# A change to a kernel

A Trainium2 kernel in Tile. Each change is traced through the code before it is run; then its result is given, and at the end why.

## The inputs

From the reference program:

~~~python
kernel_name = 'mk_gnn_ffn_d4_gnn_r8_32a928'
~~~

The reference program's inputs, by name, type and shape:

~~~text
x: float32 [256, 768]
src: int32 [4096]
dst: int32 [4096]
edge_type_3: int32 [4096]
L0_gnn_query_embs: float32 [8, 64, 768]
L0_gnn_W_rel1: float32 [3, 768, 768]
L0_gnn_W_root1: float32 [768, 768]
L0_gnn_b1: float32 [768]
L0_gnn_W_rel2: float32 [3, 768, 768]
L0_gnn_W_root2: float32 [768, 768]
L0_gnn_b2: float32 [768]
L0_gnn_Wg: float32 [768, 1536]
L0_gnn_bg: float32 [768]
L0_gnn_Wq: float32 [768, 1536]
L0_gnn_bq: float32 [768]
L0_ffn_g1: float32 [768]
L0_ffn_b1: float32 [768]
L0_ffn_g2: float32 [768]
L0_ffn_b2: float32 [768]
L0_ffn_Wr: float32 [768]
L0_ffn_br: float32 []
L0_ffn_Wq: float32 [768, 768]
L0_ffn_bq: float32 [768]
L0_ffn_Wk: float32 [768, 768]
L0_ffn_bk: float32 [768]
L0_ffn_Wv: float32 [768, 768]
L0_ffn_bv: float32 [768]
L0_ffn_Wo: float32 [768, 768]
L0_ffn_bo: float32 [768]
L0_ffn_Wm: float32 [768, 768]
L0_ffn_bm: float32 [768]
L0_ffn_W1: float32 [768, 384]
L0_ffn_bf1: float32 [384]
L0_ffn_W2: float32 [384, 768]
L0_ffn_bf2: float32 [768]
L1_gnn_W1: float32 [768, 1024]
L1_gnn_a_src1: float32 [4, 256]
L1_gnn_a_dst1: float32 [4, 256]
L1_gnn_b1: float32 [1024]
L1_gnn_g1: float32 [1024]
L1_gnn_be1: float32 [1024]
L1_gnn_Wr1: float32 [768, 1024]
L1_gnn_br1: float32 [1024]
L1_gnn_W2: float32 [1024, 768]
L1_gnn_a_src2: float32 [1, 768]
L1_gnn_a_dst2: float32 [1, 768]
L1_gnn_b2: float32 [768]
L1_gnn_g2: float32 [768]
L1_gnn_be2: float32 [768]
L1_gnn_Wr2: float32 [1024, 768]
L1_gnn_br2: float32 [768]
L1_ffn_Wr: float32 [8, 768]
L1_ffn_Wi: float32 [8, 384, 768]
L1_ffn_bi: float32 [8, 384]
L1_ffn_Wo: float32 [8, 768, 384]
L1_ffn_bo: float32 [8, 768]
L2_gnn_W1: float32 [1024, 768]
L2_gnn_att_src1: float32 [8, 128]
L2_gnn_att_dst1: float32 [8, 128]
L2_gnn_b1: float32 [1024]
L2_gnn_W2: float32 [768, 1024]
L2_gnn_att_src2: float32 [1, 768]
L2_gnn_att_dst2: float32 [1, 768]
L2_gnn_b2: float32 [768]
L2_ffn_gate_w: float32 [8, 768]
L2_ffn_gate_b: float32 [8]
L2_ffn_W1: float32 [8, 768, 768]
L2_ffn_B1: float32 [8, 768]
L2_ffn_W3: float32 [8, 768, 768]
L2_ffn_B3: float32 [8, 768]
L2_ffn_W2: float32 [8, 384, 768]
L2_ffn_B2: float32 [8, 768]
L2_ffn_Ws1: float32 [768, 768]
L2_ffn_Bs1: float32 [768]
L2_ffn_Ws3: float32 [768, 768]
L2_ffn_Bs3: float32 [768]
L2_ffn_Ws2: float32 [384, 768]
L2_ffn_Bs2: float32 [768]
L3_gnn_W: float32 [64, 64]
L3_gnn_attn_l: float32 [1, 12, 64]
L3_gnn_attn_r: float32 [1, 12, 64]
L3_gnn_W_res: float32 [64, 64]
L3_ffn_W_qkv: float32 [2304, 768]
L3_ffn_b_qkv: float32 [2304]
L3_ffn_W_gate: float32 [8, 768]
L3_ffn_b_gate: float32 [8]
L3_ffn_A: float32 [8, 16, 768]
L3_ffn_B_lora: float32 [8, 2304, 16]
L3_ffn_W_proj: float32 [768, 768]
L3_ffn_b_proj: float32 [768]
~~~

## The kernel

This version passes the check below. Parts that the changes do not touch are left out, as marked.

~~~python
from contextlib import ExitStack
import concourse.bass as bass
import concourse.tile as tile
from concourse import mybir
from concourse._compat import with_exitstack
from concourse.masks import make_identity
F32 = mybir.dt.float32
BF16 = mybir.dt.bfloat16
F16 = mybir.dt.float16
I32 = mybir.dt.int32
AF = mybir.ActivationFunctionType
OP = mybir.AluOpType
AX = mybir.AxisListType
SP = mybir.EngineType.SP
UNCHECKED = dict(skip_runtime_bounds_check_because="made on the chip within its bounds")
P = 128
N = 256
NC = 2
D = 768
KD = D // P
NE = 4096
NREL = 3
NB, LQ = 8, 64
RING, PIECE = 8, 3 * D
# ... lines 25 to 35 left out
COL_AT = {}
# ... lines 37 to 41 left out
SMALL_AT = {}
# ... lines 43 to 47 left out
def graph_ffn_stack_kernel(ctx: ExitStack, tc: tile.TileContext, a: dict, out: bass.AP):
    nc = tc.nc
    const = ctx.enter_context(tc.tile_pool(name="const", bufs=1))
    small = ctx.enter_context(tc.tile_pool(name="small", bufs=2))
    wpool = ctx.enter_context(tc.tile_pool(name="weights", bufs=RING))
# ... lines 53 to 57 left out
    def bank(name="ps"):
        turn[0] += 1
        return one_bank(("al", "sd", "al", "qy")[turn[0] % 4], name)
# ... lines 61 to 63 left out
    def acc2(name="acc"):
        return psacc.tile([P, 2, 512], F32, tag="acc", name=name)
    def st(shape, name, dtype=F32, bufs=2):
        return small.tile(shape, dtype, tag=name, name=name, bufs=bufs)
    def load_piece(pool, src, name, tag="w", bufs=None):
        kc, M = src.shape[0] // P, src.shape[1]
        t = pool.tile([P, PIECE], F32, tag=tag, name=name, bufs=bufs)[:, :kc * M].rearrange("p (c n) -> p c n", c=kc)
        nc.sync.dma_start(t, src.rearrange("(c p) n -> p c n", p=P))
        return t
# ... lines 73 to 77 left out
    pin = tc.keep_in_program_order
    def mm_t(ps, w, lo, xT, kcs, start=True, stop=True, fixed=False):
# ... lines 80 to 83 left out
    def mm_n(acc, w, xT, kcs, c, m, stop=True):
# ... lines 85 to 101 left out
        at = COL_AT[name] + i
# ... lines 103 to 106 left out
    ident = const.tile([P, P], F32, name="ident")
# ... lines 108 to 121 left out
    def norm(src, dst, d, c, g=None, b=None, spread=None):
# ... lines 123 to 129 left out
    def turn_chunk(src, dst, kcs, c, func=AF.Copy):
# ... lines 131 to 140 left out
        own = v[:, :, :, None].to_broadcast([P, NC, n, n])
# ... lines 142 to 147 left out
        mask = st([P, NC, n], name)
        nc.vector.tensor_scalar(mask, rank, float(k), None, op0=OP.is_lt)
        return mask
    def softmax8(v):
        m = st([P, NC], "sm_m")
        nc.vector.tensor_reduce(m, v, AX.X, OP.max)
        nc.vector.tensor_tensor(v, v, m[:, :, None].to_broadcast([P, NC, 8]), OP.subtract)
        nc.scalar.activation(v, v, AF.Exp)
    def normalize8(v):
        s = st([P, NC], "sm_s")
        nc.vector.tensor_reduce(s, v, AX.X, OP.add)
        nc.vector.reciprocal(s, s)
        nc.vector.tensor_tensor(v, v, s[:, :, None].to_broadcast([P, NC, 8]), OP.mult)
# ... lines 161 to 163 left out
        ps = bank("ps_router")
# ... lines 165 to 218 left out
    def gat(pool, xl, H, C, a2, cnt, neg, clamp, post, by_pair, ready=None, spread=None, fill=None):
# ... lines 220 to 222 left out
        wide = min(C, half)
        spreads, zs, rs, pts, tps, accs, due = {}, {}, {}, {}, {}, {}, []
# ... lines 225 to 268 left out
        def mix(h, d):
            if d not in accs:
                accs[d] = acc2("gat_acc")
            for lo in range(h * C, (h + w) * C, wide):
                i, at, j = lo // half, lo % half, lo // C - h
# ... lines 274 to 286 left out
        for t in range(-2, n + 3):
            now, due = due, []
# ... lines 289 to 308 left out
    def scaled(dst, acc, r, C, H, hs, d, plus):
# ... lines 310 to 313 left out
        for h in hs:
            i, at, s = h * C // half, h * C % half, slice(h * C, (h + 1) * C)
# ... lines 316 to 327 left out
    held = ctx.enter_context(tc.tile_pool(name="keep", bufs=1, space=bass.MemoryType.DRAM))
    def bias_store(pool, name, n, w):
        at, m = COL_AT[name], w * 8 * n
        ps = bank("ps_b")
        nc.tensor.transpose(ps[:m, :P], cols[:, at:at + m], ident)
        turned = pool.tile([m, P], F32, name=f"b_turned{n}")
# ... lines 334 to 337 left out
    def bias_load(pool, out, stored, n, w):
        full = pool.tile([72, w, n * P], F32, name=f"b_full{n}")
# ... lines 340 to 355 left out
    kept = held.tile([P, NC, N], F32, name="kept")
    dram = rel_ctx.enter_context(tc.tile_pool(name="dram", bufs=2, space=bass.MemoryType.DRAM))
    with tc.tile_pool(name="g0", bufs=1) as g0, tc.tile_pool(name="g0t", bufs=2) as g0t, \
            tc.tile_pool(name="g0s", bufs=3) as g0s, tc.tile_pool(name="g0w", bufs=5) as g0w:
# ... lines 360 to 364 left out
        xn = wtile("xn", (NC, D))
# ... lines 366 to 388 left out
        with tc.tile_pool(name="graph", bufs=1) as gp, tc.tile_pool(name="onehot", bufs=5) as oh:
# ... lines 390 to 401 left out
            accs = [acc2(f"cnt_acc{s}") for s in range(NC)]
            last = NE // P - 1
# ... lines 404 to 491 left out
        def node_terms(w, hT, c, i):
# ... lines 493 to 499 left out
            def place(parts):
                rows = dram.tile([P, 3, 384], BF16, tag="rows", name="hg_rows")
# ... lines 502 to 534 left out
        def blend(hT, qiT, nT, qy, c):
            cs = slice(c * P, (c + 1) * P)
            als = []
            def take():
                for i in range(2):
                    als.append(g0s.tile([P, 576], F32, tag="stg", name="al")[:, :384])
                    pin(nc.scalar.copy(als[i], al_ps[c][i]))
            first, gap = (3, 9) if c == 0 else (2, 1)
            later(1, take)
            for t in range(3):
                ks = slice(t * 2, t * 2 + 2)
                at = 256 if c == 0 or t != 1 else 0
# ... lines 547 to 561 left out
                def mix(th=th, old=old, new=new, sg=sg):
# ... lines 563 to 588 left out
        for layer in range(2):
# ... lines 590 to 593 left out
            gT = feature_tile("gT")
# ... lines 595 to 638 left out
            def total(b, f, g):
# ... lines 640 to 644 left out
            waiting, before = [], None
            for n, (b, f) in enumerate(units):
                q = qT[:, f, b * LQ:(b + 1) * LQ]
                if n % 3 == 2:
                    at = (n // 3) % 4 * LQ
# ... lines 650 to 652 left out
                if n % 3 != 2:
                    pin(nc.gpsimd.tensor_tensor(g, g, q[:, None, :].to_broadcast([P, NPB, LQ]), OP.mult))
                    waiting.append((b, f, g))
# ... lines 656 to 662 left out
                before = late[1]
# ... lines 664 to 667 left out
            hT, more = nT, []
            if layer == 0:
# ... lines 670 to 672 left out
                more = [(r, c, i) for c in range(NC) for r in range(NREL) for i in range(2)]
# ... lines 674 to 687 left out
    rows = ctx.enter_context(tc.tile_pool(name="rows", bufs=5))
    masks = ctx.enter_context(tc.tile_pool(name="masks", bufs=1))
# ... lines 690 to 692 left out
    cnt1 = masks.tile([P, NC, N], F32, name="cnt1")
    neg1 = masks.tile([P, NC, N], F32, name="neg1")
    def wide(name):
        return masks.tile([P, 2048], F32, tag="wide", name=name)
    def normed():
        return wide("xn")[:, :NC * D].rearrange("p (c d) -> p c d", c=NC)
    def row(name):
        src = a[name]
        t = rows.tile([P, 1024], F32, tag="row", name="row")[:, :src.shape[0]]
        nc.gpsimd.dma_start(t, src.partition_broadcast(P))
        return t
    with tc.tile_pool(name="f0", bufs=4) as f0, tc.tile_pool(name="f0t", bufs=5) as f0t, \
            tc.tile_pool(name="f0a", bufs=3) as f0a:
# ... lines 706 to 719 left out
        before = f0a.tile([P, NC, N], F32, name="before", bufs=1)
# ... lines 721 to 724 left out
        ps = bank("ps_score")[:, :N]
# ... lines 726 to 728 left out
        at = SMALL_AT["L0_ffn_br"]
        nc.scalar.activation(sc, ps, AF.Sigmoid, bias=smalls[:, at:at + 1])
        own = f0a.tile([P, NC], F32, name="own", bufs=1)
        mask = f0a.tile([P, NC], F32, name="mask", bufs=1)
# ... lines 733 to 744 left out
        nc.vector.tensor_scalar(keep, mask, top, None, op0=OP.is_ge)
        nc.vector.tensor_scalar(mask, mask, top, None, op0=OP.is_lt)
# ... lines 747 to 750 left out
        nc.vector.tensor_scalar(wcol, own, tot, None, op0=OP.mult)
        ps = bank("ps_pool")
# ... lines 753 to 787 left out
        bo = row("L0_ffn_bo")
# ... lines 789 to 798 left out
        accs = []
# ... lines 800 to 820 left out
        xn = normed()
# ... lines 822 to 826 left out
    def plan(tiles):
        base, room, jump, more = [0] * 8, [0] * 8, [0] * 8, []
        for u, parts in enumerate(tiles):
            at = u * P
            for r, first, n in parts:
                if first == 0:
                    base[r] = at
                assert base[r] + first == at
                room[r] += n
                at += n
        for r in range(8):
            if room[r] < min(N, 2 * N // (r + 1)):
                jump[r] = (len(tiles) + len(more)) * P - room[r] - base[r]
                more.append(r)
        return base, room, jump, more
    def ranked(pool, mask):
        def tmp(shape, name, dtype=F32):
            return pool.tile(shape, dtype, name=name)
        ps = bank("ps_pos")
        for c in range(NC):
            for q in range(c + 1):
                pin(nc.tensor.matmul(ps[:, c * 8:(c + 1) * 8], upper if q == c else ones, mask[:, q, :],
                                     start=q == 0, stop=q == c))
        for q in range(NC):
            pin(nc.tensor.matmul(ps[:, 16:24], ones, mask[:, q, :], start=q == 0, stop=q == NC - 1))
        known = tmp([P, 24], "known")
        nc.vector.tensor_copy(known, ps[:, :24])
        total = known[:, 16:24]
        gt, eq = tmp([P, 8, 8], "rank_gt"), tmp([P, 8, 8], "rank_eq")
        other = total[:, None, :].to_broadcast([P, 8, 8])
        own = total[:, :, None].to_broadcast([P, 8, 8])
        nc.vector.tensor_tensor(gt, other, own, OP.is_gt)
        nc.vector.tensor_tensor(eq, other, own, OP.is_equal)
        nc.vector.tensor_tensor(eq, eq, tri, OP.mult)
        nc.vector.tensor_tensor(gt, gt, eq, OP.add)
        rank = tmp([P, 8], "rank")
        nc.vector.tensor_reduce(rank, gt, AX.X, OP.add)
        is_r = tmp([P, 8, 8], "is_r")
        nc.vector.scalar_tensor_tensor(is_r, rank[:, None, :].to_broadcast([P, 8, 8]), float(P),
                                       by_128[:, :, None].to_broadcast([P, 8, 8]), op0=OP.mult, op1=OP.is_equal)
        nc.vector.tensor_tensor(gt, is_r, by_128[:, None, :].to_broadcast([P, 8, 8]), OP.mult)
        nc.vector.tensor_reduce(rank, gt, AX.X, OP.add)
        who = tmp([P, 8], "who", I32)
        nc.vector.tensor_scalar(who, rank, 1.0 / P, None, op0=OP.mult)
        return known[:, :16].rearrange("p (c e) -> p c e", c=NC), total, is_r, who
    def dispatch(pool, plan_t, mask, before, total, is_r):
        def tmp(shape, name, dtype=F32):
            return pool.tile(shape, dtype, name=name)
        q = tmp([P, 3, 8, 8], "of_rank")
        for i in range(3):
            nc.vector.tensor_tensor(q[:, i], is_r.rearrange("p r e -> p e r"),
# ... lines 878 to 883 stand in the diff
        nc.vector.tensor_tensor(v, v, jump, OP.mult)
        nc.vector.tensor_tensor(v, v, base, OP.add)
        nc.vector.tensor_tensor(v, v, before, OP.add)
        lo, hi = tmp([P, NC, 8], "row_lo"), tmp([P, NC, 8], "row_hi")
        nc.vector.scalar_tensor_tensor(lo, mask, -8192.0, v, op0=OP.mult, op1=OP.add)
        nc.vector.scalar_tensor_tensor(hi, mask, 8192.0, v, op0=OP.mult, op1=OP.add)
        ends = tmp([P, NC, 2], "row_ends")
        nc.vector.tensor_reduce(ends[:, :, 0], lo, AX.X, OP.min)
        nc.vector.tensor_reduce(ends[:, :, 1], hi, AX.X, OP.max)
# ... lines 893 to 919 stand in the diff
            for j in range(2):
                nc.vector.tensor_scalar(hot[:, c * 2 + j, :], count_up[:, :n * P], float(first), places[:, c, j:j + 1],
                                        op0=OP.add, op1=OP.is_equal)
        ps = bank("ps_slot")
        for u in range(n):
            for q in range(4):
                pin(nc.tensor.matmul(ps[:, u:u + 1], hot[:, q, u * P:(u + 1) * P], token[:, q // 2:q // 2 + 1],
                                     start=q == 0, stop=q == 3))
        slots = pool.tile([P, n], I32, name=name)
        nc.vector.tensor_copy(slots, ps[:, :n])
        return slots
    def down_t(acc, gT, w, c, cwT, b):
        for i in range(2):
            for k in range(3):
# ... lines 934 to 940 stand in the diff
        t = pool.tile([P, KD, P], F32, name=name)
        for k in range(0, KD, 3):
# ... lines 943 to 948 stand in the diff
        at = 0
        for r, _, n in parts:
            pin(nc.tensor.matmul(ps[at:at + n, :], xT[:, k, at:at + n], ws[r](k, lo, hi), start=start, stop=stop))
            at += n
    def down_tile(gT, ws, parts, y):
        for i in range(2):
            ps = bank("ps_y")[:, :384]
            for k in range(3):
                by_parts(ps, parts, gT, k, ws, i * 384, (i + 1) * 384, k == 0, k == 2)
# ... lines 958 to 969 stand in the diff
    sel = moe.tile([72, 8], F32, name="sel")
    b13 = moe.tile([72, 2, D], BF16, name="b13_rows")
    bi = moe.tile([72, 1, 384], BF16, name="bi_rows")
    def pick(pool, is_e, parts):
        t = pool.tile([72, P], BF16, name="own")
        at = 0
        for r, _, n in parts:
            nc.vector.tensor_copy(t[:, at:at + n], is_e[:, r:r + 1].to_broadcast([72, n]))
            at += n
        return t
    def turned(pool, g):
        gT = pool.tile([P, 3, P], F32, name="g_turned")
        ps = bank("ps_g")[:, :384].rearrange("p (k n) -> p k n", k=3)
        for k in range(3):
            pin(nc.tensor.transpose(ps[:, k, :], g[:, k * P:(k + 1) * P], ident))
        nc.scalar.copy(gT, ps)
        return gT
# ... lines 987 to 993 stand in the diff
        loaded, freed, rings, at = {}, set(), {"w": [None] * (RING - len(held_by_others)) + held_by_others}, [0]
        freed.add(None)
        def pump():
            while at[0] < len(pieces):
                key, ring, bufs, load = pieces[at[0]]
                keys = rings.setdefault(ring, [])
                if len(keys) >= bufs and keys[len(keys) - bufs] not in freed:
                    return
                loaded[key] = load()
                keys.append(key)
                at[0] += 1
        def done(*keys):
            freed.update(keys)
            pump()
        return loaded, pump, done
    TILES1 = [[(0, 0, 128)], [(0, 128, 64), (7, 0, 64)], *[[(r, 0, 128)] for r in range(1, 5)], [(5, 0, 64), (6, 0, 64)]]
    TILES2 = [[(0, 0, 128)], [(0, 128, 64), (7, 0, 64)], [(1, 0, 128)], [(3, 0, 64), (4, 0, 64)], [(2, 0, 128)],
              [(5, 0, 64), (6, 0, 64)]]
    plans = [moe.tile([P, 3, 8], F32, name=f"plan{i}") for i in range(2)]
    results = [held.tile([len(t) + len(plan(t)[3]), P, D], F32, name=f"ys{i}") for i, t in enumerate((TILES1, TILES2))]
    upper = moe.tile([P, P], F32, name="upper")
    ones = moe.tile([P, P], F32, name="ones")
    count_up = moe.tile([P, 7 * P], F16, name="count_up")
    token = moe.tile([P, NC], BF16, name="token")
    by_128 = moe.tile([P, 8], F32, name="by_128")
    def constants(pool):
        zero = pool.tile([P, D], F32, name="zero")
        nc.gpsimd.memset(zero, 0.0)
        for i, tiles in enumerate((TILES1, TILES2)):
            more = results[i][len(tiles):]
            nc.gpsimd.dma_start(more.rearrange("u p d -> p u d"), zero[:, None, :].to_broadcast([P, more.shape[0], D]))
            for j, values in enumerate(plan(tiles)[:3]):
                for r, value in enumerate(values):
                    if r == 0 or value != values[r - 1]:
                        nc.gpsimd.memset(plans[i][:, j, r:], float(value))
        nc.vector.memset(sel, 0.0)
        for g in range(3):
            r = slice(g * 32, g * 32 + 8)
            nc.vector.tensor_copy(sel[r], ident[r, g * 32:g * 32 + 8])
        nc.vector.memset(ones, 1.0)
        up_i = pool.tile([P, 7 * P], I32, name="up_i")
        nc.gpsimd.iota(up_i, pattern=[[1, 7 * P]], base=0, channel_multiplier=0)
        nc.vector.tensor_copy(count_up, up_i)
        tok_i = pool.tile([P, NC], I32, name="tok_i")
        nc.gpsimd.iota(tok_i, pattern=[[P, NC]], base=0, channel_multiplier=1)
        nc.vector.tensor_copy(token, tok_i)
        by_i = pool.tile([P, 8], I32, name="by_i")
        nc.gpsimd.iota(by_i, pattern=[[P, 8]], base=0, channel_multiplier=0)
        nc.vector.tensor_copy(by_128, by_i)
        at_i = pool.tile([P, P], I32, name="at_i")
        nc.gpsimd.iota(at_i, pattern=[[1, P]], base=0, channel_multiplier=-1)
        nc.vector.tensor_scalar(upper, at_i, 0.0, None, op0=OP.is_gt)
    with tc.tile_pool(name="g1", bufs=1) as g1, tc.tile_pool(name="g1a", bufs=2) as g1a:
# ... lines 1047 to 1049 left out
        turn_chunk(xn, h0T, KD, 0)
        turn_chunk(xn, h0T, KD, 1)
# ... lines 1052 to 1059 left out
        for c in range(NC):
            acc = acc2("xl_acc")
            mm_n(acc, w, h0T, KD, c, hc)
            for i in range(2):
                nc.scalar.copy(xl[:, c, i * 512:(i + 1) * 512], acc[:, i, :])
# ... lines 1065 to 1079 left out
        gat(g1a, xl, 4, 256, a2, cnt1, neg1, OP.add, post, False, fill=fill,
            ready=lambda h: dots(g1a, a2, xl, 1, 4, 256, (asrc, adst), (h, h + 1)))
# ... lines 1082 to 1086 left out
        asrc, adst, b2 = row("L1_gnn_a_src2"), row("L1_gnn_a_dst2"), row("L1_gnn_b2")
# ... lines 1088 to 1099 left out
        h2 = g1.tile([P, NC, D], F32, name="h2")
# ... lines 1101 to 1113 left out
        def post(d, hs, acc, rs):
            scaled(h2, acc, rs, D, 1, hs, d, b2)
            norm(h2, h2, D, d, g_row, b_row)
            nc.vector.tensor_tensor(x[:, d, :], x[:, d, :], h2[:, d, :], OP.add)
        gat(g1a, xl2, 1, D, a2, cnt1, neg1, OP.add, post, False, fill=fill,
# ... lines 1119 to 1121 left out
        xn = normed()
        for c in range(NC):
            norm(x, xn, D, c)
    def add_acc(acc, c):
        nc.vector.tensor_tensor(halves(x[:, c, :]), acc[:, :, :384], halves(x[:, c, :]), OP.add)
    def weights_t(pool, cw, n, name):
        cwT = pool.tile([n, N], F32, name=name)
        nc.vector.memset(cwT, 1.0)
        ps = bank("ps_cw")
        for c in range(NC):
            nc.tensor.transpose(ps[:8, c * P:(c + 1) * P], cw[:, c, :], ident)
        nc.vector.tensor_copy(cwT[:8, :], ps[:8, :N])
        return cwT
    with tc.tile_pool(name="f1", bufs=1) as f1, tc.tile_pool(name="f1a", bufs=2) as f1a:
        table = held.tile([N, D], F32, name="table1")
        nc.gpsimd.dma_start(table.rearrange("(c p) d -> p c d", p=P), xn)
        xT = f1.tile([P, KD, N], F32, name="xT2")
        for c in range(NC):
            turn_chunk(xn, xT, KD, c)
        bo = f1.tile([8, D], F32, name="bo1")
        nc.gpsimd.dma_start(bo, a["L1_ffn_bo"])
        cw = router(xT, a["L1_ffn_WrT"])
        mask = rank_mask(cw, 8, 2, "mask8")
        before, total, is_r, who = ranked(f1, mask)
        def load(r, kind):
            if kind == "wi":
                index[r] = nth(who, r)
            return load_piece(wpool, a["L1_ffn_WiT" if kind == "wi" else "L1_ffn_WoT"][index[r]], kind)
# ... lines 1150 to 1162 stand in the diff
        ys = results[0]
        def take(index):
            xg = gathered("xg")
            take_rows(xg, table, index)
            return xg
        def views(parts, kind):
            return {r: (lambda k, lo, hi, t=loaded[r, kind]: t[:, k, lo:hi]) for r, _, _ in parts}
        def up(xgT, parts, own):
            ps = acc2("up_acc")[:, 0, :384]
            pin(nc.tensor.matmul(ps, own, bi[:, 0, :], start=True, stop=False))
            ws = views(parts, "wi")
            for k in range(KD):
                by_parts(ps, parts, xgT, k, ws, 0, 384, False, k == KD - 1)
            g = f1a.tile([P, 384], F32, name="g1")
            nc.scalar.activation(g, ps, AF.Gelu)
            return g
        last_use = {}
        for u, parts in enumerate(TILES1):
            for r, _, _ in parts:
# ... lines 1182 to 1212 stand in the diff
            for j, r in enumerate(more):
                parts = [(r, 0, P)]
                for kind in ("wi", "wo"):
# ... lines 1216 to 1222 stand in the diff
        xT = g2.tile([P, 8, N], F32, tag="t", name="xT3")[:, :KD, :]
        w = load_w(a["L2_gnn_W1T"], "w_g3")
        xl = g2.tile([P, NC, hc], F32, tag="l", name="xl3")
        asrc, adst, b1 = row("L2_gnn_att_src1"), row("L2_gnn_att_dst1"), row("L2_gnn_b1")
        a2 = st([P, 2, NC, 8], "gat_a8")
        for c in range(NC):
            turn_chunk(xn, xT, KD, c)
        for c in range(NC):
            acc = acc2("xl3_acc")
            mm_n(acc, w, xT, KD, c, hc)
            for i in range(2):
                nc.scalar.copy(xl[:, c, i * 512:(i + 1) * 512], acc[:, i, :])
# ... lines 1235 to 1244 left out
        asrc, adst, b2 = row("L2_gnn_att_src2"), row("L2_gnn_att_dst2"), row("L2_gnn_b2")
# ... lines 1246 to 1249 left out
        for c in range(NC):
            nc.gpsimd.tensor_tensor(x[:, c, :], x[:, c, :], b2, OP.add)
        for c in range(NC):
            acc = acc2("xl4_acc")
            mm_n(acc, w, h1T, 8, c, D)
            nc.scalar.copy(halves(xl2[:, c, :]), acc[:, :, :384])
            if c == 0:
                dots(g2a, a2, xl2, 0, 1, D, (asrc, adst), (0,))
        xn = normed()
        def post(d, hs, acc, rs):
            scaled(x, acc, rs, D, 1, hs, d, x[:, d, :])
            norm(x, xn, D, d)
        gat(g2a, xl2, 1, D, a2, cnt, neg, OP.add, post, False,
            ready=lambda h: dots(g2a, a2, xl2, 1, 1, D, (asrc, adst), (0,)))
    with tc.tile_pool(name="f2", bufs=1) as f2, tc.tile_pool(name="f2a", bufs=2) as f2a:
        table = held.tile([N, D], F32, name="table2")
        nc.gpsimd.dma_start(table.rearrange("(c p) d -> p c d", p=P), xn)
        xT = f2.tile([P, KD, N], F32, name="xT4")
        for c in range(NC):
            turn_chunk(xn, xT, KD, c)
        b2 = f2.tile([9, D], F32, name="b2")
        nc.gpsimd.dma_start(b2[0:8, :], a["L2_ffn_B2"])
        nc.gpsimd.dma_start(b2[8:9, :], a["L2_ffn_Bs2"].partition_broadcast(1))
        cw = router(xT, a["L2_ffn_gate_wT"])
        def up(o, w1, w3, xT, n, b1, b3, gT):
            p1, p3 = (bank(f"ps_e{i}")[:, :2 * n].rearrange("p (k n) -> p k n", k=2) for i in range(2))
            for ps, w in ((p1, w1), (p3, w3)):
                for j in range(2):
                    mm_t(ps[:, j, :], w, j * 384 + o * P, xT, KD, fixed=True)
            h = f2a.tile([P, 2, 384], F32, tag="h2", name="hsw")[:, :, :n]
            for j in range(2):
                nc.scalar.activation(h[:, j, :], p1[:, j, :], AF.Identity, bias=b1(j * 3 + o))
            for j in range(2):
                nc.vector.scalar_tensor_tensor(h[:, j, :], p3[:, j, :], b3(j * 3 + o), h[:, j, :],
                                               op0=OP.add, op1=OP.mult)
            nc.vector.tensor_scalar(h[:, 0, :], h[:, 0, :], 7.0, None, op0=OP.min)
            nc.vector.tensor_scalar(h[:, 1, :], h[:, 1, :], 7.0, -7.0, op0=OP.min, op1=OP.max)
            sgm = f2a.tile([P, 384], F32, tag="sgm2", name="sgm")[:, :n]
            nc.scalar.activation(sgm, h[:, 0, :], AF.Sigmoid, scale=1.702)
            nc.vector.scalar_tensor_tensor(gT[:, o, :], h[:, 1, :], 1.0, h[:, 0, :], op0=OP.add, op1=OP.mult)
            nc.vector.tensor_tensor(gT[:, o, :], gT[:, o, :], sgm, OP.mult)
        ws = [load_w(a[n], "w_s") for n in ("L2_ffn_Ws1", "L2_ffn_Ws3")]
        gs = f2.tile([P, 3, N], F32, name="gs")
        def up_shared(o):
            up(o, *ws, xT, N, lambda i: col("L2_ffn_Bs1", i), lambda i: col("L2_ffn_Bs3", i), gs)
        softmax8(cw)
        normalize8(cw)
        at = SMALL_AT["L2_ffn_gate_b"]
        s8 = st([P, NC, 8], "s8")
        nc.vector.tensor_tensor(s8, cw, smalls[:, None, at:at + 8].to_broadcast([P, NC, 8]), OP.add)
        sg = st([P, NC, 4], "sg")
        nc.vector.tensor_reduce(sg, s8.rearrange("p c (g j) -> p c g j", g=4), AX.X, OP.add)
        gm = rank_mask(sg, 4, 2, "mask4")
        gneg = st([P, NC, 4], "gneg")
        nc.vector.tensor_scalar(gneg, gm, 1.0, BIG, op0=OP.subtract, op1=OP.mult)
        s4 = s8.rearrange("p c (g j) -> p (c g) j", g=4)
        for t, op in ((gm, OP.mult), (gneg, OP.add)):
            nc.vector.tensor_tensor(s4, s4, t.rearrange("p c g -> p (c g)")[:, :, None].to_broadcast([P, NC * 4, 2]), op)
# ... lines 1308 to 1315 stand in the diff
                index[r] = nth(who, r)
            src = a[f"L2_ffn_W{kind[0]}"][index[r]]
# ... lines 1318 to 1324 stand in the diff
                for r, first, _ in parts:
                    if first == 0:
                        pieces.append(((r, kind), *(("d", DOWN) if kind == "2" else ("w", RING)),
# ... lines 1328 to 1338 stand in the diff
        ys = results[1]
        def take(index):
            xg = gathered("xg")
            take_rows(xg, table, index)
            return xg
        last_use = {}
        for u, parts in enumerate(TILES2):
            for r, _, _ in parts:
                last_use[r] = u
        def free(u, kind):
            done(*[(r, kind) for r, _, _ in TILES2[u] if last_use[r] == u])
        def views(parts, kind):
            if kind == "2":
                return {r: (lambda k, lo, hi, t=loaded[r, kind]: t[:, k, lo:hi]) for r, _, _ in parts}
            return {r: (lambda k, lo, hi, r=r: loaded[r, f"{kind}{k // 3}"][:, k % 3, lo:hi]) for r, _, _ in parts}
        def up_tile(acc, xgT, parts, n, own, ks, u=None):
            if ks[0] == 0:
                for i in range(2):
                    pin(nc.tensor.matmul(acc[:, i, :384], own, b13[:, n, i * 384:(i + 1) * 384], start=True, stop=False))
            ws = views(parts, "13"[n])
            for k in ks:
                for i in range(2):
                    by_parts(acc[:, i, :384], parts, xgT, k, ws, i * 384, (i + 1) * 384, False, k == KD - 1)
                if k % 3 == 2 and u is not None:
                    free(u, f"{'13'[n]}{k // 3}")
        def gated(acc, h):
            nc.vector.tensor_tensor(h, acc[:, :, :384], h, OP.mult)
            nc.vector.tensor_scalar(h[:, 0, :], h[:, 0, :], 7.0, None, op0=OP.min)
            sgm = f2a.tile([P, 384], F32, tag="sgm2", name="sgm2")
            nc.scalar.activation(sgm, h[:, 0, :], AF.Sigmoid, scale=1.702)
            nc.vector.tensor_scalar(h[:, 1, :], h[:, 1, :], 7.0, -7.0, op0=OP.min, op1=OP.max)
            nc.vector.scalar_tensor_tensor(h[:, 1, :], h[:, 1, :], 1.0, h[:, 0, :], op0=OP.add, op1=OP.mult)
            nc.vector.tensor_tensor(sgm, h[:, 1, :], sgm, OP.mult)
            return sgm
        def first_factor(acc):
# ... lines 1374 to 1396 stand in the diff
            if last is not None:
                finish(f2a, ys[u - 1], gT, views(TILES2[u - 1], "2"), TILES2[u - 1])
# ... lines 1399 to 1429 stand in the diff
        for i, n in enumerate(("L3_gnn_WT", "L3_gnn_WresT")):
            for j in range(2):
                nc.scalar.dma_start(bd[j * 64:(j + 1) * 64, i, j * 64:(j + 1) * 64], a[n])
        own = g3.tile([P, KD, 2, 2], F32, name="own3")
        nc.vector.memset(own, 0.0)
        for i, n in enumerate(("L3_gnn_attn_l", "L3_gnn_attn_r")):
            r = row(n)
            for j in range(2):
# ... lines 1438 to 1441 left out
                nc.vector.tensor_reduce(own[js, :, i, j], t[js], AX.X, OP.add)
        xT = g3.tile([P, KD, N], F32, name="xT5")
        for c in range(NC):
            turn_chunk(xn, xT, KD, c)
        a2 = st([P, 2, NC, 12], "gat_a12")
        ps = bank("ps_a2")
        for c in range(NC):
            for k in range(KD):
                nc.tensor.matmul(ps[:, c * 24 + k * 4:c * 24 + k * 4 + 4], xT[:, k, c * P:(c + 1) * P],
                                 own[:, k].rearrange("p w j -> p (w j)"), start=True, stop=True)
# ... lines 1452 to 1457 left out
        def piece():
            i, c = pieces.pop(0)
            acc = acc2("ft_acc")
# ... lines 1461 to 1463 left out
            pin(nc.scalar.copy(halves((ft, res)[i][:, c, :]), acc[:, :, :384]))
        def spread(h, w, ps):
            for j in range(w):
                pin(nc.tensor.matmul(ps[:, j, :], own[:, h // 2, 0, j:j + 1].to_broadcast([P, P]), xT[:, h // 2, :],
# ... lines 1468 to 1471 left out
        last_xn = normed()
# ... lines 1473 to 1478 left out
        gat(g3a, ft, 12, 64, a2, cnt, neg, OP.max, post, True, spread=spread)
        xn = last_xn
    with tc.tile_pool(name="f3", bufs=1) as f3, tc.tile_pool(name="f3a", bufs=3) as f3a:
# ... lines 1482 to 1487 left out
        cw = router(xT, a["L3_ffn_W_gateT"])
        at = SMALL_AT["L3_ffn_b_gate"]
# ... lines 1490 to 1492 left out
        mask = rank_mask(cw, 8, 2, "mask8")
# ... lines 1494 to 1496 left out
        ps = bank("ps_ad").rearrange("p (c n) -> p c n", c=4)
# ... lines 1498 to 1505 left out
        ps = bank("ps_adT")[:, :N]
# ... lines 1507 to 1601 left out
~~~

## The check

Each version is built for the chip and then run in the instruction-level simulator with its race detector on. The run must end, and the outputs must be finite and agree with the reference within bounds. A version can fail by a data race, a semaphore race, a deadlock, NaN or inf, wrong values, a read of memory that it has not written, or a refusal by the build. The simulator fills memory that was never written with NaN and refuses most reads of bytes that still belong to an earlier tile. Tile gives a tile its slot at its first write; tiles of one tag take their slots in the order in which the code first writes them, while other ready work may be reordered; a deadlock over slots is found when the kernel is built.

## Change 1, to the kernel above

~~~diff
--- before.py
+++ after.py
@@ -878,6 +878,12 @@
                                     plan_t[:, i, None, :].to_broadcast([P, 8, 8]), OP.mult)
         of = tmp([P, 3, 8], "of_expert")
         nc.vector.tensor_reduce(of, q, AX.X, OP.add)
+        full = tmp([P, 8], "over_e")
+        nc.vector.tensor_tensor(full, total, of[:, 1], OP.is_gt)
+        any_f = tmp([P, 1], "over_f")
+        nc.vector.tensor_reduce(any_f, full, AX.X, OP.max)
+        over = tmp([P, 1], "over", I32)
+        nc.vector.tensor_copy(over, any_f)
         base, room, jump = (of[:, i, None, :].to_broadcast([P, NC, 8]) for i in range(3))
         v = tmp([P, NC, 8], "row_v")
         nc.vector.tensor_tensor(v, before, room, OP.is_ge)
@@ -893,27 +899,38 @@
         places = tmp([P, NC, 2], "places")
         nc.vector.tensor_scalar(places[:, :, 0], ends[:, :, 0], 8192.0, None, op0=OP.add)
         nc.vector.tensor_scalar(places[:, :, 1], ends[:, :, 1], -8192.0, None, op0=OP.add)
-        def rest(cw):
-            rows = tmp([P, NC, 2], "rows", I32)
-            nc.vector.tensor_copy(rows, places)
+        def rest(cw, last):
             weights = tmp([P, NC, 2], "row_w")
             for i, t in enumerate((lo, hi)):
                 nc.vector.tensor_tensor(t, t, ends[:, :, i, None].to_broadcast([P, NC, 8]), OP.is_equal)
                 nc.vector.tensor_tensor(t, t, cw, OP.mult)
                 nc.vector.tensor_reduce(weights[:, :, i], t, AX.X, OP.add)
-            full = tmp([P, 8], "over_e")
-            nc.vector.tensor_tensor(full, total, of[:, 1], OP.is_gt)
-            any_f = tmp([P, 1], "over_f")
-            nc.vector.tensor_reduce(any_f, full, AX.X, OP.max)
-            over = tmp([P, 1], "over", I32)
-            nc.vector.tensor_copy(over, any_f)
-            return rows, weights, over
+            rel = tmp([P, NC, 2], "row_rel")
+            nc.vector.tensor_scalar(rel, places, float(last * P), None, op0=OP.subtract)
+            mix = neg1.rearrange("p c (j n) -> p c j n", j=2)
+            for c in range(NC):
+                for j in range(2):
+                    nc.vector.tensor_scalar(mix[:, c, j, :], count_up[:, :P], rel[:, c, j:j + 1], weights[:, c, j:j + 1],
+                                            op0=OP.is_equal, op1=OP.mult)
+            nc.vector.tensor_tensor(mix[:, :, 0, :], mix[:, :, 0, :], mix[:, :, 1, :], OP.add)
+            ps = bank("ps_mix")[:, :N]
+            for c in range(NC):
+                nc.tensor.transpose(ps[:, c * P:(c + 1) * P], mix[:, c, 0, :], ident)
+            mixT = cnt1[:, 0, :]
+            nc.scalar.copy(mixT, ps)
+            kept = tmp([P, NC, 2], "row_kept")
+            nc.vector.tensor_scalar(kept, rel, 0.0, None, op0=OP.is_lt)
+            nc.vector.scalar_tensor_tensor(kept, rel, float(P), kept, op0=OP.is_ge, op1=OP.add)
+            nc.vector.tensor_tensor(weights, weights, kept, OP.mult)
+            rows = tmp([P, NC, 2], "rows", I32)
+            nc.vector.tensor_tensor(rows, places, kept, OP.mult)
+            return rows, weights, mixT
         is_e = tmp([72, 8], "is_e", BF16)
         t = tmp([72, 8, 8], "is_e8")
         nc.vector.tensor_tensor(t, is_r[:72], sel[:, None, :].to_broadcast([72, 8, 8]), OP.mult)
         with nc.allow_low_precision("sums of one 1 and seven 0"):
             nc.vector.tensor_reduce(is_e, t, AX.X, OP.add)
-        return places, is_e, rest
+        return places, is_e, over, rest
     def find(pool, places, first, n, name):
         hot = wide("hot").bitcast(BF16).rearrange("p (q m) -> p q m", q=4)[:, :, :n * P]
         for c in range(NC):
@@ -934,7 +951,7 @@
                 pin(nc.tensor.matmul(acc[:, i, :384], gT[:, k, c * P:(c + 1) * P], w(k, i * 384, (i + 1) * 384),
                                      start=k == 0, stop=False))
             pin(nc.tensor.matmul(acc[:, i, :384], cwT[:, c * P:(c + 1) * P], b[:, i * 384:(i + 1) * 384],
-                                 start=False, stop=True))
+                                 start=False, stop=False))
     def take_rows(dst, table, index):
         nc.gpsimd.indirect_dma_start(dst, None, table, bass.IndirectOffsetOnAxis(index, 0))
     def tile_t(pool, xg, name):
@@ -943,6 +960,21 @@
             ps = bank("ps_xg")[:, :384].rearrange("p (k n) -> p k n", k=3)
             for j in range(3):
                 pin(nc.tensor.transpose(ps[:, j, :], xg[:, (k + j) * P:(k + j + 1) * P], ident))
+            nc.scalar.copy(t[:, k:k + 3, :], ps)
+        return t
+    def first_rows(pool, places, name):
+        at = pool.tile([P, NC, P], F32, name="first_at")
+        for c in range(NC):
+            nc.vector.tensor_scalar(at[:, c, :], count_up[:, :P], places[:, c, 0:1], None, op0=OP.is_equal)
+            nc.vector.scalar_tensor_tensor(at[:, c, :], count_up[:, :P], places[:, c, 1:2], at[:, c, :],
+                                           op0=OP.is_equal, op1=OP.add)
+        t = pool.tile([P, KD, P], F32, name=name)
+        for k in range(0, KD, 3):
+            ps = bank("ps_xg")[:, :384].rearrange("p (k n) -> p k n", k=3)
+            for j in range(3):
+                for c in range(NC):
+                    pin(nc.tensor.matmul(ps[:, j, :], xn[:, c, (k + j) * P:(k + j + 1) * P], at[:, c, :],
+                                         start=c == 0, stop=c == NC - 1))
             nc.scalar.copy(t[:, k:k + 3, :], ps)
         return t
     def by_parts(ps, parts, xT, k, ws, lo, hi, start, stop):
@@ -958,12 +990,18 @@
             nc.scalar.copy(y[:, i * 384:(i + 1) * 384], ps)
     def add_rows(gathered, ys, rows, weights):
         table = ys.rearrange("u p d -> (u p) d")
-        xn = normed()
         for c in range(NC):
             for j in range(2):
                 y = gathered("yg")
                 take_rows(y, table, rows[:, c, j:j + 1])
                 nc.vector.scalar_tensor_tensor(x[:, c, :], y, weights[:, c, j:j + 1], x[:, c, :], op0=OP.mult, op1=OP.add)
+    def end_tiles(accs, y, mixT):
+        xn = normed()
+        for c in range(NC):
+            for i in range(2):
+                pin(nc.tensor.matmul(accs[c][:, i, :384], mixT[:, c * P:(c + 1) * P], y[:, i * 384:(i + 1) * 384],
+                                     start=False, stop=True))
+            add_acc(accs[c], c)
             norm(x, xn, D, c)
         return xn
     moe = ctx.enter_context(tc.tile_pool(name="moe", bufs=1))
@@ -987,7 +1025,9 @@
     def finish(pool, to, gT, ws, parts):
         y = pool.tile([P, D], F32, tag="y", name="y")
         down_tile(gT, ws, parts, y)
-        nc.scalar.dma_start(to, y)
+        if to is not None:
+            nc.scalar.dma_start(to, y)
+        return y
     def nth(who, r):
         return nc.values_load(who[0:1, r:r + 1], [SP], min_val=0, max_val=7, **UNCHECKED)
     def stream(pieces, held_by_others):
@@ -1150,13 +1190,7 @@
         index = {}
         loaded, pump, done = stream([((r, kind), "w", RING, lambda r=r, kind=kind: load(r, kind)) for parts in TILES1
                                      for kind in ("wi", "wo") for r, first, _ in parts if first == 0], [])
-        pump()
-        places, is_e, rest = dispatch(f1, plans[0], mask, before, total, is_r)
-        slots = find(f1, places, 0, len(TILES1), "slots1")
-        softmax8(cw)
-        nc.vector.tensor_tensor(cw, cw, mask, OP.mult)
-        normalize8(cw)
-        cwT = weights_t(f1, cw, 8, "cwT1")
+        places, is_e, over, rest = dispatch(f1, plans[0], mask, before, total, is_r)
         more = plan(TILES1)[3]
         def gathered(name):
             return f1a.tile([P, D], F32, tag="rows", name=name, bufs=4)
@@ -1182,31 +1216,6 @@
                 last_use[r] = u
         def free(u, kind):
             done(*[(r, kind) for r, _, _ in TILES1[u] if last_use[r] == u])
-        xg = take(slots[:, 0:1])
-        rows1, w1s, over = rest(cw)
-        xgT = tile_t(f1a, xg, "xgT")
-        last = None
-        for u, parts in enumerate(TILES1):
-            now = xgT
-            if u + 1 < len(TILES1):
-                xg = take(slots[:, u + 1:u + 2])
-            g = up(now, parts, pick(f1a, is_e, parts))
-            free(u, "wi")
-            if last is not None:
-                gT = turned(f1a, last)
-            if u + 1 < len(TILES1):
-                xgT = tile_t(f1a, xg, "xgT")
-            if last is not None:
-                finish(f1a, ys[u - 1], gT, views(TILES1[u - 1], "wo"), TILES1[u - 1])
-                free(u - 1, "wo")
-            last = g
-        finish(f1a, ys[u], turned(f1a, last), views(parts, "wo"), parts)
-        for c in range(NC):
-            acc = acc2("moe_acc")
-            for i in range(2):
-                pin(nc.tensor.matmul(acc[:, i, :384], cwT[:, c * P:(c + 1) * P], bo[:, i * 384:(i + 1) * 384],
-                                     start=True, stop=True))
-            add_acc(acc, c)
         count = nc.values_load(over[0:1, 0:1], min_val=0, max_val=1, **UNCHECKED)
         with tc.If(count > 0, preferred_fallthrough_block=False):
             slots = find(f1, places, len(TILES1) * P, len(more), "slots1_more")
@@ -1216,7 +1225,41 @@
                     loaded[r, kind] = load(r, kind)
                 g = up(tile_t(f1a, take(slots[:, j:j + 1]), "xgT"), parts, pick(f1a, is_e, parts))
                 finish(f1a, ys[len(TILES1) + j], turned(f1a, g), views(parts, "wo"), parts)
-        xn = add_rows(gathered, ys, rows1, w1s)
+            index.clear()
+        pump()
+        xgT = first_rows(f1a, places, "xgT")
+        slots = find(f1, places, P, len(TILES1) - 1, "slots1")
+        softmax8(cw)
+        nc.vector.tensor_tensor(cw, cw, mask, OP.mult)
+        normalize8(cw)
+        cwT = weights_t(f1, cw, 8, "cwT1")
+        end = len(TILES1) - 1
+        last = None
+        for u, parts in enumerate(TILES1):
+            now = xgT
+            if u < end:
+                xg = take(slots[:, u:u + 1])
+            if u == 0:
+                rows1, w1s, mixT = rest(cw, end)
+            g = up(now, parts, pick(f1a, is_e, parts))
+            free(u, "wi")
+            if last is not None:
+                gT = turned(f1a, last)
+            if u < end:
+                xgT = tile_t(f1a, xg, "xgT")
+            if last is not None:
+                finish(f1a, ys[u - 1], gT, views(TILES1[u - 1], "wo"), TILES1[u - 1])
+                free(u - 1, "wo")
+            last = g
+        add_rows(gathered, ys, rows1, w1s)
+        gT = turned(f1a, last)
+        accs = []
+        for c in range(NC):
+            accs.append(acc2("moe_acc"))
+            for i in range(2):
+                pin(nc.tensor.matmul(accs[c][:, i, :384], cwT[:, c * P:(c + 1) * P], bo[:, i * 384:(i + 1) * 384],
+                                     start=True, stop=False))
+        xn = end_tiles(accs, finish(f1a, None, gT, views(parts, "wo"), parts), mixT)
     with tc.tile_pool(name="g2", bufs=1) as g2, tc.tile_pool(name="g2a", bufs=2) as g2a:
         hc = 1024
         split = bias_load(g2, b13, stored["L2_ffn_B1"], 6, 2)
@@ -1308,8 +1351,9 @@
         mask = rank_mask(s8, 8, 2, "mask8")
         up_shared(0)
         before, total, is_r, who = ranked(f2, mask)
+        places, is_e, over, rest = dispatch(f2, plans[1], mask, before, total, is_r)
         index = {}
-        def load(r, kind):
+        def load(r, kind, ring=None):
             if r == "s":
                 return load_piece(f2a, a["L2_ffn_Ws2"], "w_down", "down", DOWN)
             if r not in index:
@@ -1318,7 +1362,10 @@
             if kind == "2":
                 return load_piece(f2a, src, "w_down", "down", DOWN)
             h = int(kind[1])
-            return load_piece(wpool, src[h * 384:(h + 1) * 384, :], "w_e")
+            src = src[h * 384:(h + 1) * 384, :]
+            if ring is not None:
+                return load_piece(f2a, src, "w_down", "down", DOWN)
+            return load_piece(wpool, src, "w_e")
         DOWN, pieces = 3, []
         for parts in TILES2:
             for kind in ("10", "11", "30", "31", "2"):
@@ -1328,11 +1375,6 @@
                                        lambda r=r, kind=kind: load(r, kind)))
         pieces.append((("s", "2"), "d", DOWN, lambda: load("s", "2")))
         loaded, pump, done = stream(pieces, ["s0", "s1", "s2", "s3"])
-        pump()
-        up_shared(1)
-        places, is_e, rest = dispatch(f2, plans[1], mask, before, total, is_r)
-        slots = find(f2, places, 0, len(TILES2), "slots2")
-        nc.vector.tensor_tensor(cw, cw, mask, OP.mult)
         more = plan(TILES2)[3]
         def gathered(name):
             return f2a.tile([P, D], F32, tag="rows", name=name, bufs=4)
@@ -1374,23 +1416,46 @@
             h = f2a.tile([P, 2, 384], F32, tag="h2", name="h2")
             nc.scalar.copy(h, acc[:, :, :384])
             return h
+        up_shared(1)
+        count = nc.values_load(over[0:1, 0:1], min_val=0, max_val=1, **UNCHECKED)
+        with tc.If(count > 0, preferred_fallthrough_block=False):
+            slots = find(f2, places, len(TILES2) * P, len(more), "slots2_more")
+            for j, r in enumerate(more):
+                parts = [(r, 0, P)]
+                index[r] = nth(who, r)
+                own = pick(f2a, is_e, parts)
+                xgT = tile_t(f2a, take(slots[:, j:j + 1]), "xgT")
+                for n in range(2):
+                    acc = acc2("more_acc")
+                    for h in range(2):
+                        loaded[r, f"{'13'[n]}{h}"] = load(r, f"{'13'[n]}{h}", f2a)
+                        up_tile(acc, xgT, parts, n, own, range(h * 3, h * 3 + 3))
+                    if n == 0:
+                        h2 = first_factor(acc)
+                loaded[r, "2"] = load(r, "2")
+                finish(f2a, ys[len(TILES2) + j], turned(f2a, gated(acc, h2)), views(parts, "2"), parts)
+            index.clear()
+        pump()
+        slots = find(f2, places, 0, len(TILES2), "slots2")
         xg = take(slots[:, 0:1])
+        nc.vector.tensor_tensor(cw, cw, mask, OP.mult)
         up_shared(2)
         done("s0", "s1", "s2", "s3")
-        rows2, w2s, over = rest(cw)
+        end = len(TILES2) - 1
+        rows2, w2s, mixT = rest(cw, end)
         cwT = weights_t(f2, cw, 9, "cwT2")
         xgT = tile_t(f2a, xg, "xgT")
         last = None
         for u, parts in enumerate(TILES2):
             own, now = pick(f2a, is_e, parts), xgT
-            if u + 1 < len(TILES2):
+            if u < end:
                 xg = take(slots[:, u + 1:u + 2])
             acc = acc2("up1_acc")
             up_tile(acc, now, parts, 0, own, range(6), u)
             h = first_factor(acc)
             if last is not None:
                 gT = turned(f2a, last)
-            if u + 1 < len(TILES2):
+            if u < end:
                 xgT = tile_t(f2a, xg, "xgT")
             acc = acc2("up3_acc")
             up_tile(acc, now, parts, 1, own, range(3), u)
@@ -1399,31 +1464,15 @@
                 free(u - 1, "2")
             up_tile(acc, now, parts, 1, own, range(3, 6), u)
             last = gated(acc, h)
+        add_rows(gathered, ys, rows2, w2s)
         ws2 = views([("s", 0, P)], "2")["s"]
-        acc = acc2("moe2_acc0")
-        down_t(acc, gs, ws2, 0, cwT, b2)
-        add_acc(acc, 0)
-        finish(f2a, ys[u], turned(f2a, last), views(parts, "2"), parts)
-        acc = acc2("moe2_acc1")
-        down_t(acc, gs, ws2, 1, cwT, b2)
-        add_acc(acc, 1)
-        count = nc.values_load(over[0:1, 0:1], min_val=0, max_val=1, **UNCHECKED)
-        with tc.If(count > 0, preferred_fallthrough_block=False):
-            slots = find(f2, places, len(TILES2) * P, len(more), "slots2_more")
-            for j, r in enumerate(more):
-                parts = [(r, 0, P)]
-                index[r] = nth(who, r)
-                for kind in ("10", "11", "30", "31", "2"):
-                    loaded[r, kind] = load(r, kind)
-                own = pick(f2a, is_e, parts)
-                xgT = tile_t(f2a, take(slots[:, j:j + 1]), "xgT")
-                acc = acc2("up1_acc")
-                up_tile(acc, xgT, parts, 0, own, range(6))
-                h = first_factor(acc)
-                acc = acc2("up3_acc")
-                up_tile(acc, xgT, parts, 1, own, range(6))
-                finish(f2a, ys[len(TILES2) + j], turned(f2a, gated(acc, h)), views(parts, "2"), parts)
-        xn = add_rows(gathered, ys, rows2, w2s)
+        accs = []
+        for c in range(NC):
+            accs.append(acc2("moe2_acc"))
+            down_t(accs[c], gs, ws2, c, cwT, b2)
+            if c == 0:
+                gT = turned(f2a, last)
+        xn = end_tiles(accs, finish(f2a, None, gT, views(parts, "2"), parts), mixT)
     with tc.tile_pool(name="g3", bufs=1) as g3, tc.tile_pool(name="g3a", bufs=2) as g3a:
         bd = g3.tile([P, 2, P], F32, name="bd")
         nc.vector.memset(bd, 0.0)
~~~

### Trace

**Step 1. The hunks in order.**
- `dispatch`: `over_e`, `over_f` and `over` move out of `rest` to before `v`. `rest(cw, last)` builds `rel`, a mixing matrix in `neg1`, its transpose in a bank, `mixT` in `cnt1[:, 0, :]`, and `kept`. The function returns four values.
- `down_t`: the bias matmul loses `stop=True`.
- New `first_rows`: `first_at` [P,2,128] F32, result [P,6,128]; it reads `xn` on TensorE.
- `add_rows` loses `normed()` and the norm. New `end_tiles` does the last matmuls, `add_acc`, norm.
- `finish` may skip its store and returns `y`.
- f1: the `tc.If` moves to before `pump()`; `first_rows` replaces tile 0's gather; `find` starts at row 128 with 6 tiles; the end uses two `acc` tiles.
- f2: `dispatch` moves up, `load` gains `ring`, the `tc.If` moves before `pump()`, and the end changes as in f1.

**Step 2. Overflow flag.** `nc.vector.tensor_tensor(full, total, of[:, 1], OP.is_gt)` needs `total` from `ranked` and `of` from the reduce just above it. Both are written before it. `over` is I32 [P,1], written by the copy before `values_load`. The move is sound, and both callers unpack four values.

**Step 3. Numbers in `rest`.** For f1, `end` = 6, so `last * P` = 768. A place of 770 gives rel 2, and column 2 of `mix` takes the weight. For that place, kept = (2<0) + (2>=128) = 0, so the gather weight is 0 and the row is 0, which is inside the table. A place of 100 gives rel -668 and kept 1. A place of 900 in the overflow tiles gives rel 132 and kept 1, row 900, which is ys[7]. The skipped ys[6] is never gathered. Can an unwritten DRAM row be read? Row 0 belongs to ys[0], which `finish(f1a, ys[u - 1], ...)` writes at u=1, so it cannot.

**Step 4. Shapes in `rest`.** `neg1` is [P,2,256]; split with j=2 it is [P,2,2,128]. `count_up[:, :P]` is F16 with integers to 127, exact. `rel` and `weights` are both F32 pointer scalars, so the one-dtype rule holds. The two transposes fill 256 columns of a bank, and ScalarE copies them to `cnt1[:, 0, :]` [P,256]. `cnt1` and `neg1` are last used by the printed `gat` calls of g1; printed g2 and g3 calls pass `cnt, neg`. Lines 1235-1244 are left out and are not guessed at.

**Step 5. `mixT` as lhsT.** `mixT[:, c * P:(c + 1) * P]` is [slot, token] after the transpose, and `y` is [slot, 384]. The product is [token, 384], with K = 128. Correct orientation. For each c and i the bias matmul opens the group with `start=True` and `end_tiles` adds with `start=False`. acc is [P,2,512] F32, so i=0 and i=1 are in different 2 KiB banks and neither clears the other's bits. In f2, `down_t` opens with k == 0 and the group closes in `end_tiles`.

**Step 6. `first_rows` values.** `at[token, col]` is 1 where either place equals col. lhsT is `xn[:, c, (k+j)*P ...]` [token, d], rhs `at[:, c, :]` [token, slot], giving [d, slot]. k=0 covers chunks 0..2, k=3 covers 3..5; each j has its own 128 columns and closes its c pair before the next j opens. Values are right, provided `xn` still holds the normalised rows.

**Step 7. Who owns the bytes of `xn`?** `normed()` returns `wide("xn")[...]`, and `wide` is `masks.tile([P, 2048], F32, tag="wide", name=name)` in a pool with `bufs=1`. So the tag has one slot. `find` begins with `hot = wide("hot").bitcast(BF16)...`: another tile of the same tag, hence the same slot. The sequence for f1 after the change is:
1. End of g1: `xn = normed()`, written by `norm(x, xn, D, c)`. It takes the slot.
2. Table store and `turn_chunk(xn, xT, KD, c)` read it.
3. Inside the If: `slots = find(f1, places, len(TILES1) * P, len(more), "slots1_more")`. The first write of `hot`, a `tensor_scalar` for c=0, j=0, needs the slot.
4. After the If: `first_rows(f1a, places, "xgT")` has matmuls reading `xn[:, c, ...]`.
5. Then the second `find`.

**Step 8. Can `hot` get the slot?** Is there a rebinding of `xn` between 2 and 4? The old `xn = normed()` in `add_rows` was local, and in f1 the name is assigned only at the very end by `end_tiles`. So `first_rows` reads the g1 tile. That tile's release depends on all its accessors, and the last accessors are the 12 matmuls of `first_rows`. The write of `hot` waits for that release.

**Step 9. Can those matmuls run ahead?** The If is scheduled as one unit, and its inner instructions do not interleave with outside ones. The `first_rows` matmuls are wrapped in `pin`, as are `find`'s matmuls inside the If: `pin(nc.tensor.matmul(ps[:, u:u + 1], hot[...]...))`. The order of first writes within a tag puts the If first: its body and the `first_rows` matmuls write bank tiles of the same tags. So `hot` waits for `first_rows`, and `first_rows` stands behind the If. That is a cycle whatever count is at run time, because slots are given when the kernel is built. `len(more)` is positive if the plan has any overflow expert: in `TILES1`, room for expert 7 is 64 < min(256, 64) = false; expert 1 has 128 < min(256, 256) = 256, so `more` is not empty, and `hot` is written for certain.

**Step 10. The same question for f2.** There `xn` is read by the `table2` store and `turn_chunk`, both before the If, and no `first_rows` call follows. `end_tiles` calls `normed()` after the last `find`. No cycle there.

**Step 11. Weight slots in f2's If.** The shared weights hold `s0..s3` of the `w` ring until `up_shared(2)`, after the If. The overflow path loads its halves through `load(..., f2a)` into tag "down", 3 slots. Order 10, 11, 30, 31, 2: the fourth load needs the slot of 10, whose reads in `up_tile` with h=0 come earlier. It drains. The down bytes are PIECE wide, the same size. `index.clear()` makes `nth` reload later.

**Step 12. f1's weight slots.** The overflow loads come before `pump()`, and each tile's readers stand inside the same trip, so the ring turns. `views(parts, "wi")` is called after both keys are loaded.

**Step 13. Weighing.** The arithmetic of the mixing matrix, PSUM groups and masked rows holds. The one fault is the single "wide" slot: `hot` inside f1's If is first written before the last read of `xn` by `first_rows`. Tile ties release to all accessors, so the wait closes on itself rather than letting stale bytes be read. The forecast is a slot deadlock reported at build time; a foreign-tile read would be the less likely form.

Verdict before the run: it deadlocks (chance of passing: 5 in 100).

### Result

The version deadlocked.

~~~text
DeadlockException: Deadlock detected!
Tile row_5611 (needed by I-5612, InstDMACopy from kernel.py::702) is waiting for a slot of tag 'row' (without tag= or offset=, a tile's tag is its name) of pool 'rows' (bufs=5); all of that tag's slots are held by row_5253, row_5255, row_5257, row_5607, row_5609.
Tile hot_4415 (needed by I-4414, BassTileConditionalBlock from kernel.py::1220) is waiting for a slot of tag 'wide' of pool 'masks' (bufs=1); all of that tag's slots are held by xn_4275.
If the tiles on a line above must be live at the same time, raise bufs= for their tag or give some of them another tag.
  line 1647, in kernel: with tile.TileContext(nc) as tc:
~~~

## Trying a fix

Steps 7 to 9 found this fault: `hot_4415`, needed by the conditional block I-4414, waits for the one 'wide' slot, held by `xn_4275`. The 'row' line is likely its consequence. The repair puts the last reads of `xn`, those of `first_rows`, before the block.

~~~diff
--- before.py
+++ after.py
@@ -1192,4 +1192,5 @@
                                      for kind in ("wi", "wo") for r, first, _ in parts if first == 0], [])
         places, is_e, over, rest = dispatch(f1, plans[0], mask, before, total, is_r)
+        xgT = first_rows(f1a, places, "xgT")
         more = plan(TILES1)[3]
         def gathered(name):
@@ -1228,5 +1229,4 @@
             index.clear()
         pump()
-        xgT = first_rows(f1a, places, "xgT")
         slots = find(f1, places, P, len(TILES1) - 1, "slots1")
         softmax8(cw)
~~~

With `first_rows` ahead of the block, nothing behind the block reads `xn`, so `hot` can take the 'wide' slot. The new risk is that one of the two `xgT` slots of `f1a` stays held across the block. Its five overflow tiles must share the other, which drains because `up` ends its reads before the next `tile_t` copy. A second fault, hidden in the moved f2 block or in the left-out lines, is the larger doubt. Chance of passing: 82 in 100.

The patched version deadlocked.

~~~text
DeadlockException: Deadlock detected!
Tile row_5611 (needed by I-5612, InstDMACopy from kernel.py::702) is waiting for a slot of tag 'row' (without tag= or offset=, a tile's tag is its name) of pool 'rows' (bufs=5); all of that tag's slots are held by row_5253, row_5255, row_5257, row_5607, row_5609.
Tile xgT_4476 (needed by I-4436, BassTileConditionalBlock from kernel.py::1221) is waiting for a slot of tag 'xgT' (without tag= or offset=, a tile's tag is its name) of pool 'f1a' (bufs=2); only 1 of that tag's slots is held (by xgT_4412), but this control-flow block can't start until as many are free as its body uses.
If the tiles on a line above must be live at the same time, raise bufs= for their tag or give some of them another tag.
  line 1647, in kernel: with tile.TileContext(nc) as tc:
~~~

### A second try, on top of the first

The wait of `hot` is gone, so the first cause was right. The patch fell short: it held an `xgT` across the block. The 'xgT' line says that pool `f1a` has two slots, that `xgT_4412`, the tile from `first_rows`, holds one, and that the block I-4436 cannot start until as many are free as its body uses. The body makes five `xgT` tiles over the two slots, so it needs both. `xgT_4412` is last read by `up` for tile 0, behind the block. Its draining inside the block does not count. This repair keeps the early result outside any tag whose slots the body uses up. The f1 tile `xT2` suits: its only use after `turn_chunk` is `router(xT, ...)`, and it needs no new space. The 'row' line is likely a consequence again.

~~~diff
--- before.py
+++ after.py
@@ -963,5 +963,5 @@
             nc.scalar.copy(t[:, k:k + 3, :], ps)
         return t
-    def first_rows(pool, places, name):
+    def first_rows(pool, places, t):
         at = pool.tile([P, NC, P], F32, name="first_at")
         for c in range(NC):
@@ -969,5 +969,4 @@
             nc.vector.scalar_tensor_tensor(at[:, c, :], count_up[:, :P], places[:, c, 1:2], at[:, c, :],
                                            op0=OP.is_equal, op1=OP.add)
-        t = pool.tile([P, KD, P], F32, name=name)
         for k in range(0, KD, 3):
             ps = bank("ps_xg")[:, :384].rearrange("p (k n) -> p k n", k=3)
@@ -1192,5 +1191,5 @@
                                      for kind in ("wi", "wo") for r, first, _ in parts if first == 0], [])
         places, is_e, over, rest = dispatch(f1, plans[0], mask, before, total, is_r)
-        xgT = first_rows(f1a, places, "xgT")
+        xgT = first_rows(f1a, places, xT[:, :, :P])
         more = plan(TILES1)[3]
         def gathered(name):
~~~

The block now finds both `xgT` slots free, and `first_at` is released before it. `xT2` is [P, 6, 256], so its first 128 columns hold the [P, 6, 128] result, and the copies wait for the router's reads. No space is added. In f2 the overflow block opens before any `xgT`, `rows` or `down` tile outside it, so the same rule should hold there. What remains is a fault of the change not yet reached, or a left-out reader of a slot. Chance of passing: 82 in 100.

The patched version passed the check.

The run confirms both causes: neither wait returns, and the 'row' wait went too with no 'row' line edited. It cures the slot cycle; it was not run on a chip. It was not tested whether the overflow path ran. The copies into `xT2` gain no order, since `places` already rests on the router's result. Given up is only the place of `first_rows` behind the block; a separately named tile in `f1` would also serve, if it fits.

## Why change 1 failed

The deciding rule is that a slot returns only after every reader of its tile, and that slots are given at build time, whatever the flag is at run time. It comes from the code's `bufs=1` and from the first message. Before the change tile 0 was gathered from `table`, so `xn` was last read by the table store and `turn_chunk`, ahead of every `find`.

The first try met a second rule, stated by its message: a conditional block starts only when as many slots of a tag are free as its body uses. A tile that lives across the block and is not used in its body must therefore stay out of a tag whose slots the body uses up.

On a chip. The build stops while the instructions are being ordered, so no program exists and nothing reaches a chip.

The trace in hindsight. The forecast was right, and by the real cause. Steps 7 to 9 decided it, and they hold. The 12 matmuls recount as 2 values of k, 3 of j and 2 of c; room 128 < 256 for expert 1 makes `more` non-empty.

Step 4 left open lines that are not printed, for `cnt1` and `neg1`. Steps 3, 5, 6, 11 and 12 were not run in the failing version. The patched version keeps the code they cover, except that `first_rows` is called before the block and fills `xT2`, and it passed. It leaves the skipped last tile unwritten, as the change did, so its pass agrees with step 3 that those rows are never gathered. The trace named no second fault; the 'xgT' wait came from the first try, which carried a tile across the block.

To carry over. When a block or read is moved across a `tc.If`, list for each tag the last read of the tile whose slot the next one takes (with one slot, the tile just before it) and the first write of that next tile, counting writes inside the conditional as certain. A read left behind such a write, where it cannot be scheduled ahead of it, closes a slot cycle at build time. Then check that no tile held across the block and not used in its body takes a slot that the body needs: those slots must be free before it starts.
